# A change to a kernel

A Trainium2 kernel in raw Bass. Each change is traced through the code before it is run; then its result is given, and at the end why.

## The inputs

The reference program's inputs, by name, type and shape:

~~~text
x: float32 [64, 128, 256]
ctx_1024: float32 [64, 128, 256]
mask_BxS2_ik0: int32 [64, 128]
mask_BxS2_bk0: bool [64, 128]
L0_attn_in_proj_w: float32 [1312, 256]
L0_attn_conv_w: float32 [512, 1, 4]
L0_attn_conv_b: float32 [512]
L0_attn_A_log: float32 [32]
L0_attn_Dp: float32 [32]
L0_attn_dt_bias: float32 [32]
L0_attn_norm_w: float32 [512]
L0_attn_out_proj_w: float32 [256, 512]
L0_xattn_Wq: float32 [256, 256]
L0_xattn_bq: float32 [256]
L0_xattn_Wk: float32 [256, 256]
L0_xattn_bk: float32 [256]
L0_xattn_Wv: float32 [256, 256]
L0_xattn_bv: float32 [256]
L0_ffn_Wr: float32 [256, 16]
L0_ffn_Wg: float32 [16, 256, 128]
L0_ffn_Wu: float32 [16, 256, 128]
L0_ffn_Wd: float32 [16, 128, 256]
L0_ffn_Sg: float32 [256, 256]
L0_ffn_Su: float32 [256, 256]
L0_ffn_Sd: float32 [256, 256]
L1_attn_w_qkv: float32 [256, 768]
L1_attn_w_proj: float32 [256, 256]
L1_xattn_ln_x_w: float32 [256]
L1_xattn_ln_x_b: float32 [256]
L1_xattn_ln_l_w: float32 [256]
L1_xattn_ln_l_b: float32 [256]
L1_xattn_Wq: float32 [256, 512]
L1_xattn_Wkv: float32 [256, 1024]
L1_xattn_q_scale: float32 [64]
L1_xattn_k_scale: float32 [64]
L1_xattn_Wo: float32 [512, 256]
L1_xattn_ln_o_w: float32 [256]
L1_xattn_ln_o_b: float32 [256]
L1_ffn_weight: float32 [256, 256]
~~~

## The kernel

This version passes the check below. Parts that the changes do not touch are left out, as marked.

~~~python
from contextlib import ExitStack
import numpy as np
import concourse.bass as bass
from concourse import mybir
F32 = mybir.dt.float32
BF16 = mybir.dt.bfloat16
F16 = mybir.dt.float16
I32 = mybir.dt.int32
U32 = mybir.dt.uint32
U8 = mybir.dt.uint8
ACT = mybir.ActivationFunctionType
ALU = mybir.AluOpType
AX = mybir.AxisListType
NB, T, D = 64, 128, 256
P = 128
DC = D // P
DI, NH, HP, NS, NCONV = 512, 32, 16, 128, 4
IC = DI // P
AH, AW = 16, 16
NG = AH // 4
NE, FF, FS = 16, 128, 256
NBLK = NE + FS // FF
XH, XW = 8, 64
LN_EPS, RMS_EPS, L2_EPS, Q_EPS = 1e-5, 1e-5, 1e-12, 1e-8
MASK0 = 10000.0
NEG = -1e30
ROUND = 1.5 * 2.0 ** 23
CHAIN0, CHAIN1 = 38, 19
PCHAIN0, PCHAIN1 = 3, 9
def two_layers(nc, x_d, ctx_d, m0_d, m1_d, w_in, conv_w, conv_b, a_log, d_p, dt_bias, norm_w, w_out,
               wq0, bq0, wk0, bk0, wv0, bv0, w_r, w_g, w_u, w_d, s_g, s_u, s_d, w_qkv, w_proj,
               lnx_w, lnx_b, lnl_w, lnl_b, wq1, wkv1, q_sc, k_sc, wo1, lno_w, lno_b, w_tern, out_d):
    with ExitStack() as ctx:
        def sb(name, shape, dt=F32):
            return ctx.enter_context(nc.sbuf_tensor(name, shape, dt))
        PER = {}
        SEM = {}
        BASE = {"out_done": 16}
        def sig(name, per=1):
            SEM[name] = ctx.enter_context(nc.semaphore(name))
            PER[name] = per
        def share(names):
            sig(names[0], len(names))
            for k, n in enumerate(names):
                SEM[n], PER[n], BASE[n] = SEM[names[0]], len(names), k
        def at(name, b, k=1):
            return b * PER[name] + k + BASE.get(name, 0)
        Win = sb("Win", [P, DC, 2 * DI + 2 * NS + NH])
        Wout = sb("Wout", [P, IC, D])
        Wq0 = sb("Wq0", [P, DC, D])
# ... lines 51 to 65 left out
        Wql = sb("Wql", [P, DC, XH * XW])
        Wkvl = sb("Wkvl", [P, DC, 2 * XH * XW])
        Wol = sb("Wol", [P, IC, D])
        Wtq = sb("Wtq", [P, DC, D], BF16)
        wscale = sb("wscale", [P, 4])
        convw = sb("convw", [P, IC, NCONV])
        convb = sb("convb", [P, IC])
        normw = sb("normw", [P, IC])
        Aneg = sb("Aneg", [P, NH])
        Dpb = sb("Dpb", [P, NH])
        dtb = sb("dtb", [P, NH])
        qks = sb("qks", [P, 2])
        lnx = sb("lnx", [P, 2, DC])
        lnl = sb("lnl", [P, 2, DC])
        lno = sb("lno", [P, 2, D])
        ident = sb("ident", [P, P])
        identb = sb("identb", [P, P], BF16)
        triu = sb("triu", [P, P])
        strict = sb("strict", [P, P])
        causal = sb("causal", [P, 4, P], BF16)
        ones = sb("ones", [P, P])
        onesb = sb("onesb", [1, P], BF16)
        iota = sb("iota", [P, NE])
        half_pow = sb("half_pow", [P, XH])
        eps = sb("eps", [P, 2])
        x = sb("x", [P, D])
        ctx0 = sb("ctx0", [P, D])
        mask0i = sb("mask0i", [1, T], I32)
        mrow = sb("mrow", [P, NG, T], F16)
        big0 = sb("big0", [P, 6144])
        xn0 = sb("xn0", [P, D])
        xT0 = sb("xT0", [P, DC, T])
# ... lines 98 to 101 left out
        th0 = sb("th0", [P, DI])
        xs2 = sb("xs2", [P, IC, T])
        bcT = sb("bcT", [P, 2, T])
        cbm = sb("cbm", [P, T])
        dts = sb("dts", [P, 8, NH])
        xdt = sb("xdt", [P, DI])
        ss0 = sb("ss0", [P, 4])
# ... lines 109 to 143 left out
        A = [ctx.enter_context(nc.psum_tensor(f"A{i}", [P, 512], F32)) for i in range(4)]
        B = [ctx.enter_context(nc.psum_tensor(f"B{i}", [P, 512], F32)) for i in range(4)]
        def cut(t, at, c):
            return t[:, at:at + c * P].rearrange("p (c t) -> p c t", c=c)
        Wt = cut(big0, 0, 2 * DC).rearrange("p (c h) t -> p c (h t)", c=DC)
        y2 = xc[:, :, :].rearrange("p c t -> p (c t)")
        sq0 = xs2[:, :, :].rearrange("p c t -> p (c t)")
        xD, yT, ctxT, o0, x2 = th0, cut(xdt, 0, IC), cut(gz, 0, DC), xn0, x1
        QT0, KT0 = cut(big0, 4096, NG), cut(big0, 4608, DC)
        thf, hg, hh, hT = (big0[:, 512 * k:512 * k + 512] for k in range(4))
        QT1, KT1 = qlT, klT[:, 0, :].rearrange("p (c t) -> p c t", c=DC)
        sq1, qn = big1[:, 2048:2560], big1[:, 512:1024]
        kn = big1[:, 1024:2048].rearrange("p (c n) -> p c n", c=2)
        olT, o1, oT1, lT, fo, xf = cut(big1, 512, IC), xn1, xT1, xT1, l5, l5
        R = big0[:, 0:4096].rearrange("p (h t) -> p h t", t=T)
        Ed = [big0[:, 4096 + 512 * i:4608 + 512 * i].rearrange("p (h t) -> p h t", t=T) for i in range(2)]
        Mh = [big0[:, 5120 + 512 * i:5632 + 512 * i].rearrange("p (h t) -> p h t", t=T) for i in range(2)]
        Yt = big0[:, 0:1024]
        S0 = big0[:, 0:2048].rearrange("p (j g k) -> p j g k", j=4, g=NG)
        PT0 = big0[:, 2048:4096].rearrange("p (j g q) -> p j g q", j=4, g=NG)
        S1 = big1[:, 0:2048].rearrange("p (j g k) -> p j g k", j=4, g=NG)
        PT1 = big1[:, 2048:4096].rearrange("p (j g q) -> p j g q", j=4, g=NG)
        for n, per in (("x_in", 16), ("ctx0_in", 16), ("mask0_in", 16), ("ctx1_in", 16), ("mask1_in", 16), ("out_done", 16)):
            sig(n, per)
        for LNS in (("ln1", "ln2", "ln3"), ("ln4", "lnc", "ln5", "ln6", "lno", "ln7")):
            for what in ("var", "rstd", "xn"):
                share([f"{n}_{what}" for n in LNS])
            for what in ("Tps", "T"):
                share([f"{n}_{what}" for n in LNS if n not in ("ln5", "lno", "ln7")])
        for n, per in (("ip", 3), ("bcT", 1), ("xpad", 1), ("tz", 1), ("dt_abs", 1), ("dt_pre", 1),
                       ("dt_exp", 1), ("a", 1), ("R", 4), ("conv", 1), ("conv_th", 1), ("xs2", 1), ("CB", 1),
                       ("cbm", 1), ("xsT", 1), ("xdt", 1), ("arg", 8), ("E", 8), ("M", 8), ("Yk", 8), ("Yt", 2), ("Yb", 2), ("y2", 1), ("ss", 1),
                       ("rms", 1), ("yg", 1), ("yTps", 1), ("yT", 1), ("mamba", 1), ("x1", 1),
                       ("ctxTps", 1), ("ctxT", 1), ("mrow", 1), ("qk0", 3), ("q0c", 1), ("k0c", 1), ("v0c", 1), ("S0", 4), ("S0max", 4), ("P0", 4),
                       ("PT0ps", 4), ("PT0v", 2), ("PT0s", 2), ("PV0", 2), ("OT0", 1), ("x2", 1),
                       ("rout", 1), ("rmax", 1), ("rexp", 1), ("cw", 1), ("gu", 10), ("gth", 5), ("hh", 5),
                       ("hTps", 5), ("hT", 5), ("down", 1), ("x3", 1)):
            sig(n, per)
        for n, per in (("qk1", 3), ("q1c", 1), ("k1c", 1), ("v1c", 1), ("S1", 4), ("S1max", 4), ("P1", 4), ("PT1ps", 4), ("PT1v", 2), ("PT1s", 2), ("PV1", 2), ("OT1", 1),
                       ("o1", 1), ("oT1ps", 1), ("oT1", 1), ("proj1", 1), ("x4", 1), ("mrow1", 1),
# ... lines 184 to 193 left out
        for n in ("passed_SP", "passed_DVE", "passed_Pool"):
            sig(n)
        for n in ("w_in", "pads", "consts", "dve_setup", "act_setup", "pe_setup"):
            sig(n, 0)
        steps = {"dve0": 0, "dve1": 0, "pool0": 0, "pool1": 0}
        def link(eng, name, b, ins, bare=False):
            if name in steps:
                steps[name] += 1
            ins.then_inc(SEM[name], 1)
            eng.wait_ge(SEM[name], at(name, b, steps.get(name, 1)))
            if bare:
                eng.sem_inc(SEM[f"passed_{eng.engine.name}"], 1)
        def weave(gen0, gen1, order=None):
            gens = (gen0, gen1)
            come_to = [next(g, None) if g else None for g in gens]
            for layer, name in order or ORDER:
                while come_to[layer] == name:
                    come_to[layer] = next(gens[layer], None)
            assert come_to == [None, None], come_to
            for n in ("dve0", "dve1", "pool0", "pool1"):
                assert steps[n] in (0, PER[n]), (n, steps[n])
                steps[n] = 0
        def program(eng, first, layer0, layer1):
            weave(first(0), None, [(0, "ln1"), (0, "ln1a"), (0, "ln1n")])
            weave(layer0(0, 1), None)
            with eng.Fori(0, NB - 2) as i:
                weave(layer0(i + 1, i + 2), layer1(i))
            weave(layer0(NB - 1, None), layer1(NB - 2))
            weave(None, layer1(NB - 1))
        WOVEN = """
# ... lines 224 to 231 left out
        ORDER = [(k % 2, step) for k, run in enumerate(WOVEN.split("|")) for step in run.split()]
        Pl = big1[:, 0:2048].rearrange("p (k n) -> p k n", k=4)
        PTl = big1[:, 2048:4096].rearrange("p (k n) -> p k n", k=4)
        BANKS_DONE = (0, 2, 1, 3)
        def head_at(k, i):
            return 2 * (2 * (k % 2) + i) + k // 2
# ... lines 238 to 242 left out
            def load(dst, src, slow=False):
                nonlocal n_w
                sp.dma_start(dst, src, allow_slow_non_contiguous=slow).then_inc(SEM["w_in"], 16)
                n_w += 16
            def chunks(dst, src):
                load(dst[:, :, :], src.rearrange("(c p) n -> p c n", p=P))
# ... lines 249 to 288 left out
            def in0(b, first=False):
                if not first:
                    sp.wait_ge(SEM["x1"], at("x1", b, 0))
                sp.dma_start(x[:, :], x_d[bass.ds(b, 1)].rearrange("a p d -> (a p) d")).then_inc(SEM["x_in"], 16)
                if not first:
                    sp.wait_ge(SEM["ctxTps"], at("ctxTps", b, 0))
                sp.dma_start(ctx0[:, :], ctx_d[bass.ds(b, 1)].rearrange("a p d -> (a p) d")).then_inc(SEM["ctx0_in"], 16)
                if not first:
                    sp.wait_ge(SEM["mrow"], at("mrow", b, 0))
                sp.dma_start(mask0i[:, :], m0_d[bass.ds(b, 1), :]).then_inc(SEM["mask0_in"], 16)
            def in1(b, first=False):
                if not first:
                    sp.wait_ge(SEM["lnc_xn"], at("lnc_xn", b - 1))
                sp.dma_start(ctx1[:, :], ctx_d[bass.ds(b, 1)].rearrange("a p d -> (a p) d")).then_inc(SEM["ctx1_in"], 16)
                if not first:
                    sp.wait_ge(SEM["mrow1"], at("mrow1", b, 0))
                    sp.sem_inc(SEM["passed_SP"], 1)
                sp.dma_start(mask1i[:, :], m1_d[bass.ds(b, 1), :]).then_inc(SEM["mask1_in"], 16)
            def out1(b):
                sp.wait_ge(SEM["x6"], at("x6", b))
                sp.dma_start(out_d[bass.ds(b, 1)].rearrange("a p d -> (a p) d"), x6[:, :]).then_inc(SEM["out_done"], 16)
# ... lines 310 to 321 left out
        def _(pool):
# ... lines 323 to 329 left out
            g.memset(half_pow[:], -0.5)
            g.memset(eps[:, 0:1], LN_EPS)
            g.memset(eps[:, 1:2], 16.0 * RMS_EPS)
            g.memset(cw[:], 0.5)
            g.memset(onesb[:], 1.0)
            g.memset(causal[:], 0.0)
            g.memset(ident[:], 0.0)
            g.memset(identb[:], 0.0)
            g.memset(triu[:], 1.0)
            g.memset(strict[:], 1.0)
            g.memset(ones[:], 1.0).then_inc(SEM["pads"], 1)
            pool.wait_ge(SEM["pads"], 1)
            g.affine_select(out=ident[:, :], in_=ident[:, :], compare_op=ALU.not_equal, fill=1.0, base=0,
                            pattern=[[-1, P]], channel_multiplier=1)
            g.affine_select(out=identb[:, :], in_=identb[:, :], compare_op=ALU.not_equal, fill=1.0, base=0,
                            pattern=[[-1, P]], channel_multiplier=1)
            g.affine_select(out=triu[:, :], in_=triu[:, :], compare_op=ALU.is_ge, fill=0.0, base=0,
                            pattern=[[1, P]], channel_multiplier=-1)
            g.affine_select(out=strict[:, :], in_=strict[:, :], compare_op=ALU.is_gt, fill=0.0, base=0,
                            pattern=[[-1, P]], channel_multiplier=1)
            g.affine_select(out=causal[:, :, :], in_=causal[:, :, :], compare_op=ALU.is_ge, fill=NEG, base=0,
                            pattern=[[0, 4], [-1, P]], channel_multiplier=1)
            g.iota(iota[:, :], pattern=[[1, NE]], base=0, channel_multiplier=0,
                   allow_small_or_imprecise_dtypes=True).then_inc(SEM["consts"], 1)
            def rstd(n, mv, b, c):
                pool.wait_ge(SEM[f"{n}_var"], at(f"{n}_var", b))
                link(pool, c, b, g.tensor_tensor(mv[:, 2:3], mv[:, 1:2], eps[:, 0:1], ALU.add))
                g.tensor_tensor(mv[:, 3:4], mv[:, 2:3], half_pow[:, 0:1], ALU.pow).then_inc(SEM[f"{n}_rstd"], 1)
            def first(b):
                yield "ln1"
                rstd("ln1", mv0, b, "ln1_eps")
            def layer0(b, following):
                yield "cv1"
                pool.wait_ge(SEM["a"], at("a", b))
                for k in range(4):
                    h = slice(8 * k, 8 * k + 8)
                    g.tensor_tensor(R[:, h, :], triu[:, :].unsqueeze(1).broadcast_to([P, 8, T]),
                                    dts[:, 7, h].unsqueeze(2).broadcast_to([P, 8, T]), ALU.mult).then_inc(SEM["R"], 1)
                yield "y1"
                pool.wait_ge(SEM["ss"], at("ss", b))
                link(pool, "pool0", b, g.tensor_tensor(ss0[:, 1:2], ss0[:, 0:1], eps[:, 1:2], ALU.add))
                g.tensor_tensor(ss0[:, 2:3], ss0[:, 1:2], half_pow[:, 0:1], ALU.pow).then_inc(SEM["rms"], 1)
                yield "ln2"
                rstd("ln2", mv0, b, "pool0")
                yield "ln3"
                rstd("ln3", mv0, b, "pool0")
                if following is not None:
                    yield from first(following)
            def layer1(b):
# ... lines 379 to 382 left out
                def unit(k):
                    yield f"lq{k}"
                    pool.wait_ge(SEM["latss"], at("latss", b, k + 1))
                    link(pool, "pool1", b, g.tensor_tensor(l2[:, k, :], l2[:, k, :], half_pow[:, :], ALU.pow), bare=True)
                    g.tensor_scalar(l2[:, k, :], l2[:, k, :], 1.0 / L2_EPS, None, ALU.min).then_inc(SEM["latr"], 1)
                yield from unit(0)
                yield "ln5"
                rstd("ln5", mv1, b, "pool1")
                yield "ln6"
                rstd("ln6", mv1, b, "pool1")
                pool.wait_ge(SEM["ln5_xn"], at("ln5_xn", b))
                g.tensor_tensor(x4[:, :], x4[:, :], lno[:, 1, :], ALU.add).then_inc(SEM["x4b"], 1)
                yield from unit(1)
# ... lines 396 to 398 left out
                yield "ln7"
                rstd("ln7", mv1, b, "pool1")
            program(pool, first, layer0, layer1)
        @block.vector
        def _(dve):
            v = nc.vector
            dve.wait_ge(SEM["w_in"], loads[0])
            dve.wait_ge(SEM["consts"], 1)
            v.memset(x6[:], 0.0).then_inc(SEM["out_done"], 16)
            for c in range(IC):
                v.tensor_scalar(Wout[:, c, :], Wout[:, c, :], normw[:, c:c + 1], None, ALU.mult)
            dve.wait_ge(SEM["act_setup"], 1)
            v.tensor_scalar(Aneg[:, :], Aneg[:, :], -1.0, None, ALU.mult)
            for k in range(2):
                v.tensor_reduce(par[:, k:k + 1], ident[:, :].rearrange("p (a s w) -> p a s w", s=2, w=AW)[:, :, k, :], AX.XY, ALU.add)
            v.tensor_scalar(qks[:, 0:1], qks[:, 0:1], qks[:, 1:2], None, ALU.mult)
            v.tensor_reduce(wscale[:, 0:1], Wt[:, :, :], AX.XY, ALU.add, apply_absolute_value=True).then_inc(SEM["dve_setup"], 1)
            dve.wait_ge(SEM["pe_setup"], 1)
            dve.wait_ge(SEM["dve_setup"], 1)
            v.tensor_scalar(par[:, :], par[:, :], AW ** -0.5, None, ALU.mult)
            v.memset(mask_w[0:1, :], MASK0)
            v.tensor_scalar(wscale[:, 1:2], A[0][:, 0:1], 1.0 / (D * D), Q_EPS, ALU.mult, ALU.add).then_inc(SEM["dve_setup"], 1)
# ... lines 421 to 428 left out
            dve.wait_ge(SEM["dve_setup"], 5)
            v.tensor_scalar(Wtq[:, :, :], Wt[:, :, :], 1.0, -1.0, ALU.min, ALU.max)
            v.tensor_scalar(wscale[:, 3:4], wscale[:, 1:2], 1.0 / 127.0, None, ALU.mult).then_inc(SEM["dve_setup"], 1)
            dve.wait_ge(SEM["dve_setup"], 6)
            def norm(n, src, dst, st, mv, c, b, then):
                link(dve, c, b, v.bn_stats(st[:, :], src), bare=True)
                v.bn_aggr(mv[:, 0:2], st[:, :]).then_inc(SEM[f"{n}_var"], 1)
                yield then
                dve.wait_ge(SEM[f"{n}_rstd"], at(f"{n}_rstd", b))
                v.tensor_scalar(dst[:, :], src, mv[:, 0:1], mv[:, 3:4], ALU.subtract, ALU.mult).then_inc(SEM[f"{n}_xn"], 1)
            def scores(b, banks, S, mx, n):
                for j in range(4):
                    yield f"m{j}"
                    dve.wait_ge(SEM[f"S{n}"], at(f"S{n}", b, j + 1))
                    pj = banks[j][:, :].rearrange("p (g k) -> p g k", g=NG)
                    largest = v.tensor_reduce(mx[:, 4 * j:4 * j + 4], pj, AX.X, ALU.max, negate=True)
                    if j < 2:
                        link(dve, f"dve{n}", b, largest)
                        v.tensor_tensor(S[:, j, :, :], pj, mx[:, 4 * j:4 * j + 4].unsqueeze(2).broadcast_to([P, NG, T]),
                                        ALU.add).then_inc(SEM[f"S{n}max"], 1)
                    else:
                        largest.then_inc(SEM[f"S{n}max"], 1)
            def evac(b, banks, PT, n):
                for j in (0, 2):
                    yield f"t{j}"
                    dve.wait_ge(SEM[f"PT{n}ps"], at(f"PT{n}ps", b, j + 1))
                    v.tensor_copy(PT[:, j, :, :], banks[j][:, :].rearrange("p (g q) -> p g q", g=NG)).then_inc(SEM[f"PT{n}v"], 1)
            def headout(b, bank, rc, o, c):
                pv = bank[:, :].rearrange("p (h w) -> p h w", w=32)
                link(dve, c, b, v.reciprocal(rc[:, :].unsqueeze(2), pv[:, :, AW:AW + 1]))
                return v.tensor_tensor(o[:, :].rearrange("p (h w) -> p h w", w=AW), pv[:, :, 0:AW],
                                       rc[:, :].unsqueeze(2).broadcast_to([P, AH, AW]), ALU.mult)
            def first(b):
                yield "ln1"
                dve.wait_ge(SEM["x_in"], at("x_in", b, 16))
                yield from norm("ln1", x[:, :], xn0, st0, mv0, "ln1_st", b, "ln1a")
            def layer0(b, following):
                L = lambda ins, bare=False: link(dve, "dve0", b, ins, bare)
                yield "ip2"
                dve.wait_ge(SEM["ip"], at("ip", b, 2))
                v.tensor_tensor(dts[:, 0, :], A[3][:, 2 * T:2 * T + NH], dtb[:, :], ALU.add).then_inc(SEM["dt_pre"], 1)
                yield "ip3"
                dve.wait_ge(SEM["dt_exp"], at("dt_exp", b))
                u, s, s2, q = dts[:, 1, :], dts[:, 2, :], dts[:, 3, :], dts[:, 4, :]
                L(v.tensor_scalar(dts[:, 5, :], u, 2.0, None, ALU.add))
                L(v.reciprocal(dts[:, 5, :], dts[:, 5, :]))
                L(v.tensor_tensor(s, u, dts[:, 5, :], ALU.mult))
                L(v.tensor_tensor(s2, s, s, ALU.mult))
                L(v.tensor_scalar(q, s2, 1.0 / 15, None, ALU.mult))
                for k in (13, 11, 9, 7, 5, 3):
                    L(v.scalar_tensor_tensor(q, q, 1.0 / k, s2, ALU.add, ALU.mult))
                L(v.scalar_tensor_tensor(q, q, 1.0, s, ALU.add, ALU.mult))
                L(v.tensor_scalar(dts[:, 0, :], dts[:, 0, :], 0.0, None, ALU.max))
                L(v.scalar_tensor_tensor(dts[:, 6, :], q, 2.0, dts[:, 0, :], ALU.mult, ALU.add))
                v.tensor_tensor(dts[:, 7, :], dts[:, 6, :], Aneg[:, :], ALU.mult).then_inc(SEM["a"], 1)
                yield "cv1"
                dve.wait_ge(SEM["xpad"], at("xpad", b))
                for k in range(NCONV):
                    for c in range(IC):
                        src, wk = xpad[:, c, k:k + T], convw[:, c, k:k + 1]
                        if k == 0:
                            last = v.tensor_scalar(xc[:, c, :], src, wk, convb[:, c:c + 1], ALU.mult, ALU.add)
                        else:
                            last = v.scalar_tensor_tensor(xc[:, c, :], src, wk, xc[:, c, :], ALU.mult, ALU.add)
                    if k < NCONV - 1:
                        L(last)
                    else:
                        last.then_inc(SEM["conv"], 1)
                yield "cv2"
                dve.wait_ge(SEM["CB"], at("CB", b))
                v.tensor_tensor(cbm[:, :], A[0][:, 0:T], triu[:, :], ALU.mult).then_inc(SEM["cbm"], 1)
                dve.wait_ge(SEM["conv_th"], at("conv_th", b))
                v.scalar_tensor_tensor(xs2[:, :, :].rearrange("p c t -> p (c t)"), th0[:, :], 1.0,
                                       xc[:, :, :].rearrange("p c t -> p (c t)"), ALU.add, ALU.mult).then_inc(SEM["xs2"], 1)
                yield "cv3"
                dve.wait_ge(SEM["xsT"], at("xsT", b))
                heads = lambda t: t.rearrange("p (h w) -> p h w", w=HP)
                wide = lambda t: t.unsqueeze(2).broadcast_to([P, NH, HP])
                v.tensor_tensor(heads(xdt[:, :]), heads(A[1][:, :]), wide(dts[:, 6, :]), ALU.mult)
                v.tensor_tensor(heads(xD[:, :]), heads(A[1][:, :]), wide(Dpb[:, :]), ALU.mult).then_inc(SEM["xdt"], 1)
                for k in range(8):
                    yield f"ssd{k + 1}"
                    dve.wait_ge(SEM["E"], at("E", b, k + 1))
                    if k >= 2:
                        dve.wait_ge(SEM["Yk"], at("Yk", b, k - 1))
                    v.tensor_tensor(Mh[k % 2], Ed[k % 2], cbm[:, :].unsqueeze(1).broadcast_to([P, 4, T]),
                                    ALU.mult).then_inc(SEM["M"], 1)
                    if k == 0:
                        dve.wait_ge(SEM["tz"], at("tz", b))
                        v.scalar_tensor_tensor(gz[:, :], tz[:, :], 1.0, A[2][:, :], ALU.add, ALU.mult)
                yield "y1"
                for half in range(2):
                    dve.wait_ge(SEM["Yb"], at("Yb", b, half + 1))
                    o = slice(half * DI // 2, (half + 1) * DI // 2)
                    last = v.tensor_tensor(heads(y2[:, o]), A[1 + half][:, :].rearrange("p (h w) -> p h w", w=32)[:, :, 0:HP],
                                           heads(xD[:, o]), ALU.add)
# ... lines 525 to 527 left out
                dve.wait_ge(SEM["mask0_in"], at("mask0_in", b, 16))
                v.tensor_scalar(mrow[0:1, :, :], mask0i[:, :].unsqueeze(1).broadcast_to([1, NG, T]), 1.0, -1.0,
                                ALU.mult, ALU.add).then_inc(SEM["mrow"], 1)
                yield "y3h"
# ... lines 532 to 539 left out
                v.tensor_tensor(KT0[:, :, :], A[3][:, 0:D].rearrange("p (c k) -> p c k", c=DC),
                                bqk0[:, 1, :].unsqueeze(2).broadcast_to([P, DC, T]), ALU.add).then_inc(SEM["k0c"], 1)
                yield "qk3"
                dve.wait_ge(SEM["qk0"], at("qk0", b, 3))
# ... lines 544 to 555 left out
                dve.wait_ge(SEM["rout"], at("rout", b))
                v.tensor_reduce(rt[:, 0, 0:1], A[2][:, 0:NE], AX.X, ALU.max, negate=True).then_inc(SEM["rmax"], 1)
                yield "g0"
                dve.wait_ge(SEM["rexp"], at("rexp", b))
# ... lines 560 to 597 left out
            def layer1(b):
                L = lambda ins: link(dve, "dve1", b, ins)
# ... lines 600 to 619 left out
                def unit(k):
                    yield f"lq{k}"
                    dve.wait_ge(SEM["latsq"], at("latsq", b, k + 1))
                    v.tensor_reduce(l2[:, k, :], heads(sq1[:, :]), AX.X, ALU.add).then_inc(SEM["latss"], 1)
                    yield f"ln{k}u"
                    dve.wait_ge(SEM["latr"], at("latr", b, k + 1))
                    v.tensor_tensor(heads(dst[k]), heads((B[3], B[0], B[1])[k][:, :]), l2[:, k, :].unsqueeze(2).broadcast_to([P, XH, XW]),
                                    ALU.mult).then_inc(SEM["latn"], 1)
# ... lines 628 to 685 left out
        def _(act):
            s = nc.scalar
            act.wait_ge(SEM["w_in"], loads[0])
            s.activation(Aneg[:, :], Aneg[:, :], ACT.Exp).then_inc(SEM["act_setup"], 1)
            act.wait_ge(SEM["dve_setup"], 6)
            def copyT(n, bank, dst, b, wb=None):
                act.wait_ge(SEM[f"{n}_Tps"], at(f"{n}_Tps", b))
                pt = bank[:, 0:DC * T].rearrange("p (c t) -> p c t", c=DC)
                if wb is None:
                    s.activation(dst[:, :, :], pt, ACT.Copy).then_inc(SEM[f"{n}_T"], 1)
                else:
                    for c in range(DC):
                        last = s.activation(dst[:, c, :], pt[:, c, :], ACT.Identity, bias=wb[:, 1, c:c + 1], scale=wb[:, 0, c:c + 1])
                    last.then_inc(SEM[f"{n}_T"], 1)
            def attention(b, banks, QT, V, S, PT, mx, n):
# ... lines 701 to 710 left out
                else:
# ... lines 712 to 717 left out
                    act.wait_ge(SEM["qk1"], at("qk1", b, 3))
                    s.activation(V[:, :, 0:AW], banks[1][:, 0:D].rearrange("p (h w) -> p h w", w=AW), ACT.Copy).then_inc(SEM["v1c"], 1)
                for j in range(4):
                    yield f"m{j}"
# ... lines 722 to 729 left out
                for j in (1, 3):
                    yield f"t{j}"
                    act.wait_ge(SEM[f"PT{n}ps"], at(f"PT{n}ps", b, j + 1))
                    s.activation(PT[:, j, :, :], banks[j][:, :].rearrange("p (g q) -> p g q", g=NG), ACT.Copy).then_inc(SEM[f"PT{n}s"], 1)
                yield "pv3"
                act.wait_ge(SEM[f"PV{n}"], at(f"PV{n}", b))
                s.activation(S[:, 0, :, :], banks[0][:, :].rearrange("p (g q) -> p g q", g=NG), ACT.Copy).then_inc(SEM[f"OT{n}"], 1)
            def first(b):
                yield "ln1n"
                copyT("ln1", A[0], xT0, b)
            def layer0(b, following):
                yield "ip1"
                act.wait_ge(SEM["ip"], at("ip", b))
                s.activation(xpad[:, :, NCONV - 1:], A[1][:, :].rearrange("p (c t) -> p c t", c=IC), ACT.Copy).then_inc(SEM["xpad"], 1)
                yield "ip2"
                act.wait_ge(SEM["dt_pre"], at("dt_pre", b))
                s.activation(dts[:, 1, :], dts[:, 0, :], ACT.Abs).then_inc(SEM["dt_abs"], 1)
                s.activation(bcT[:, :, :], A[3][:, 0:2 * T].rearrange("p (c t) -> p c t", c=2), ACT.Copy).then_inc(SEM["bcT"], 1)
                act.wait_ge(SEM["dt_abs"], at("dt_abs", b))
                s.activation(dts[:, 1, :], dts[:, 1, :], ACT.Exp, scale=-1.0).then_inc(SEM["dt_exp"], 1)
                yield "ip3h"
                act.wait_ge(SEM["ip"], at("ip", b, 3))
                s.activation(tz[:, :], A[2][:, :], ACT.Tanh, scale=0.5).then_inc(SEM["tz"], 1)
                yield "cv2"
                act.wait_ge(SEM["conv"], at("conv", b))
                s.activation(th0[:, :], xc[:, :, :].rearrange("p c t -> p (c t)"), ACT.Tanh, scale=0.5).then_inc(SEM["conv_th"], 1)
                for k in range(8):
                    yield f"ssd{k}"
                    act.wait_ge(SEM["arg"], at("arg", b, k + 1))
                    if k >= 2:
                        act.wait_ge(SEM["M"], at("M", b, k - 1))
                    s.activation(Ed[k % 2], (A[0], A[3])[k % 2][:, :].rearrange("p (h t) -> p h t", t=T),
                                 ACT.Exp).then_inc(SEM["E"], 1)
                    if k == 5:
                        act.wait_ge(SEM["Yk"], at("Yk", b, 4))
                        s.activation(Yt[:, 0:512], A[1][:, :], ACT.Copy).then_inc(SEM["Yt"], 1)
                yield "ssd8"
                act.wait_ge(SEM["Yk"], at("Yk", b, 8))
                s.activation(Yt[:, 512:1024], A[2][:, :], ACT.Copy).then_inc(SEM["Yt"], 1)
                yield "y1"
                act.wait_ge(SEM["y2"], at("y2", b))
                s.activation(sq0[:, :], y2[:, :], ACT.Square, scale=2.0 * DI ** -0.5, accum_out=ss0[:, 0:1]).then_inc(SEM["ss"], 1)
                yield "y2"
                act.wait_ge(SEM["yTps"], at("yTps", b))
                s.activation(yT[:, :, :], A[0][:, :].rearrange("p (c t) -> p c t", c=IC), ACT.Copy).then_inc(SEM["yT"], 1)
                yield "ln2"
                act.wait_ge(SEM["ctxTps"], at("ctxTps", b))
                s.activation(ctxT[:, :, :], A[1][:, 0:DC * T].rearrange("p (c t) -> p c t", c=DC), ACT.Copy).then_inc(SEM["ctxT"], 1)
                yield "ln2n"
                copyT("ln2", A[0], xT0, b)
                yield from attention(b, A, QT0, V0, S0, PT0, mx0, 0)
                yield "ln3n"
                copyT("ln3", A[1], xT0, b)
                yield "r1"
                act.wait_ge(SEM["rmax"], at("rmax", b))
                s.activation(rt[:, 1, :], A[2][:, 0:NE], ACT.Exp, bias=rt[:, 0, 0:1], accum_out=rt[:, 0, 1:2]).then_inc(SEM["rexp"], 1)
                for k in range(5):
                    n = 4 if k < 4 else 2
                    yield f"g{k}h"
                    act.wait_ge(SEM["gu"], at("gu", b, 2 * k + 1))
                    if k >= 1:
                        act.wait_ge(SEM["hh"], at("hh", b, k))
                    s.activation(thf[:, 0:n * FF], A[0][:, 0:n * FF], ACT.Tanh, scale=0.5).then_inc(SEM["gth"], 1)
                    if k == 4 and following is not None:
                        yield from first(following)
                    yield f"e{k + 1}"
                    act.wait_ge(SEM["hTps"], at("hTps", b, k + 1))
                    s.activation(hT[:, 0:n * FF], A[2][:, 0:n * FF], ACT.Copy).then_inc(SEM["hT"], 1)
            def layer1(b):
                yield "ln4n"
                copyT("ln4", B[0], xT1, b)
                def square(k):
                    yield f"lq{k}"
                    act.wait_ge(SEM["lat"], at("lat", b, (1, 3, 4)[k]))
                    if k:
                        act.wait_ge(SEM["latss"], at("latss", b, k))
                    s.activation(sq1[:, :], (B[3], B[0], B[1])[k][:, :], ACT.Square).then_inc(SEM["latsq"], 1)
# ... lines 807 to 809 left out
                act.wait_ge(SEM["lat"], at("lat", b, 2))
                s.activation(Vl[:, 0, :], B[2][:, :], ACT.Copy).then_inc(SEM["Vl"], 1)
                yield "oT"
                act.wait_ge(SEM["oT1ps"], at("oT1ps", b))
                s.activation(oT1[:, :, :], B[1][:, 0:DC * T].rearrange("p (c t) -> p c t", c=DC), ACT.Copy).then_inc(SEM["oT1"], 1)
                yield "ln6n"
                copyT("ln6", B[1], lT, b, lnl)
# ... lines 817 to 819 left out
                act.wait_ge(SEM["lat"], at("lat", b, 5))
                s.activation(Vl[:, 1, :], B[2][:, :], ACT.Copy).then_inc(SEM["Vl"], 1)
                for k, (bank, dst) in enumerate(((B[3], klT[:, :, 0:T]), (B[0], qlT[:, :, :]), (B[1], klT[:, :, T:2 * T]))):
                    yield f"lT{k}"
                    act.wait_ge(SEM["qlTps"], at("qlTps", b, k + 1))
                    src = bank[:, :].rearrange("p (m t) -> p m t", m=4)
                    if k == 1:
                        s.activation(dst, src, ACT.Copy, scale=qks[:, 0:1]).then_inc(SEM["qlT"], 1)
                    else:
                        s.activation(dst, src, ACT.Copy).then_inc(SEM["qlT"], 1)
                yield "lP0"
                act.wait_ge(SEM["mxl"], at("mxl", b))
# ... lines 832 to 839 left out
                for k in (1, 3):
                    yield f"lt{k}"
                    act.wait_ge(SEM["PTlps"], at("PTlps", b, k + 1))
                    s.activation(PTl[:, k, :], B[k][:, :], ACT.Copy).then_inc(SEM["PTls"], 1)
                yield "lo"
                act.wait_ge(SEM["PVl"], at("PVl", b))
                s.activation(olT[:, :, :], B[0][:, :].rearrange("p (c t) -> p c t", c=IC), ACT.Copy).then_inc(SEM["olT"], 1)
                yield "aT"
                act.wait_ge(SEM["aqTps"], at("aqTps", b))
                s.activation(aqT[:, :, :], B[3][:, 0:T].bitcast(BF16).rearrange("p (c t) -> p c t", c=DC), ACT.Copy).then_inc(SEM["aqT"], 1)
            program(act, first, layer0, layer1)
        @block.tensor
        def _(pe):
            mm = nc.tensor.matmul
            pe.wait_ge(SEM["dve_setup"], 1)
            pe.wait_ge(SEM["consts"], 1)
            mm(A[0][:, 0:1], ones[:, :], wscale[:, 0:1], start=True, stop=True).then_inc(SEM["pe_setup"], 1)
            pe.wait_ge(SEM["dve_setup"], 6)
            def dot(out, lhs, rhs, n=DC):
                for c in range(n):
                    last = mm(out, lhs(c), rhs(c), start=c == 0, stop=c == n - 1)
                return last
            def dot_halves(step, out, lhs, rhs, n=DC):
                for c in range(n):
                    if c == n // 2:
                        yield f"{step}h"
                    last = mm(out, lhs(c), rhs(c), start=c == 0, stop=c == n - 1)
                return last
            def transposes(out, src, n):
                for c in range(n):
                    last = nc.tensor.transpose(out[:, c * P:(c + 1) * P], src[:, c * P:(c + 1) * P], ident[:, :])
                return last
            def lnT(n, src, bank, b):
                pe.wait_ge(SEM[f"{n}_xn"], at(f"{n}_xn", b))
                transposes(bank, src, DC).then_inc(SEM[f"{n}_Tps"], 1)
            def attention(b, banks, QT, KT, V, S, PT, n, causal_, meanwhile=()):
# ... lines 876 to 888 left out
                for g in range(NG):
                    if g:
                        yield f"S{g}"
                    for j in range(4):
                        r = slice(32 * j, 32 * j + 32)
                        last = mm(banks[j][:, g * T:(g + 1) * T], QT[r, g, :], KT[r, g // 2, :], start=False, stop=g == NG - 1)
                        if g == NG - 1:
                            last.then_inc(SEM[f"S{n}"], 1)
# ... lines 897 to 903 left out
                for j in range(4):
# ... lines 905 to 908 left out
                    for g in range(NG):
                        h = 8 * (g // 2) + 2 * j + g % 2
                        last = mm(banks[0][32 * (h % 4):32 * (h % 4) + AW + 1, h // 4 * T:(h // 4 + 1) * T], V[:, h, :], PT[:, j, g, :], start=True, stop=True)
                last.then_inc(SEM[f"PV{n}"], 1)
                yield from meanwhile
                yield "ot"
                pe.wait_ge(SEM[f"OT{n}"], at(f"OT{n}", b))
                transposes(banks[1], S[:, 0, :, :].rearrange("p g q -> p (g q)"), NG).then_inc(SEM[f"PV{n}"], 1)
            def arg(b, k):
                pe.wait_ge(SEM["R"], at("R", b, k // 2 + 1))
                if k >= 2:
                    pe.wait_ge(SEM["E"], at("E", b, k - 1))
                mm((A[0], A[3])[k % 2][:, :], strict[:, :], R[:, 4 * k:4 * k + 4, :], start=True, stop=True).then_inc(SEM["arg"], 1)
            def heads(bank, W, src):
                for k in range(DC):
                    last = dot(bank[:, k * T:(k + 1) * T], lambda c: W[:, c, k * P:(k + 1) * P], lambda c: src[:, c, :])
                return last
            def gate_up(b, k):
                cols = slice(4 * k * FF, min(4 * (k + 1), NBLK) * FF)
                n = cols.stop - cols.start
                if k >= 1:
                    pe.wait_ge(SEM["hh"], at("hh", b, k))
                last = yield from dot_halves(f"g{k}", A[0][:, 0:n], lambda c: xT0[:, c, :], lambda c: Wg[:, c, cols])
                last.then_inc(SEM["gu"], 1)
                yield f"u{k}"
                last = yield from dot_halves(f"u{k}", A[1][:, 0:n], lambda c: xT0[:, c, :], lambda c: Wu[:, c, cols])
                last.then_inc(SEM["gu"], 1)
            def first(b):
                yield "ln1n"
                lnT("ln1", xn0, A[0], b)
            def layer0(b, following):
                tok = lambda c: xT0[:, c, :]
                yield "ip1"
                pe.wait_ge(SEM["ln1_T"], at("ln1_T", b))
                for k in range(IC):
                    if k == 2:
                        yield "ip1b"
                    last = dot(A[1][:, k * T:(k + 1) * T], lambda c: Win[:, c, k * P:(k + 1) * P], tok)
                last.then_inc(SEM["ip"], 1)
                yield "ip2"
                if not isinstance(b, int) or b > 0:
                    pe.wait_ge(SEM["x3"], at("x3", b, 0))
                dot(A[3][:, 2 * T:2 * T + NH], tok, lambda c: Win[:, c, 2 * DI + 2 * NS:])
                for k in range(2):
                    last = dot(A[3][:, k * T:(k + 1) * T], lambda c: Win[:, c, 2 * DI + k * NS:2 * DI + (k + 1) * NS], tok)
                last.then_inc(SEM["ip"], 1)
                yield "ip3"
                last = yield from dot_halves("ip3", A[2][:, :], tok, lambda c: Win[:, c, DI:2 * DI])
                last.then_inc(SEM["ip"], 1)
                yield "cv1"
                pe.wait_ge(SEM["bcT"], at("bcT", b))
                mm(A[0][:, 0:T], bcT[:, 0, :], bcT[:, 1, :], start=True, stop=True).then_inc(SEM["CB"], 1)
                yield "cv3"
                pe.wait_ge(SEM["xs2"], at("xs2", b))
                transposes(A[1], xs2[:, :, :].rearrange("p c t -> p (c t)"), IC).then_inc(SEM["xsT"], 1)
                yield "ssd0"
                pe.wait_ge(SEM["cbm"], at("cbm", b))
                arg(b, 0)
                arg(b, 1)
                pe.wait_ge(SEM["xdt"], at("xdt", b))
                for k in range(8):
                    yield f"ssd{k + 1}"
                    if k < 6:
                        arg(b, k + 2)
                    pe.wait_ge(SEM["M"], at("M", b, k + 1))
                    for i in range(4):
                        h = 4 * k + i
                        last = mm(A[1 + k // 4][32 * i:32 * i + HP, (k % 4) * T:(k % 4 + 1) * T], xdt[:, h * HP:(h + 1) * HP], Mh[k % 2][:, i, :],
                                  start=True, stop=True)
                    last.then_inc(SEM["Yk"], 1)
                    if k in (5, 7):
                        if k == 7:
                            yield "y0"
                        half = k // 7
# ... lines 983 to 988 left out
                pe.wait_ge(SEM["yT"], at("yT", b))
                last = yield from dot_halves("y3", A[3][:, 0:D], lambda c: yT[:, c, :], lambda c: Wout[:, c, :], IC)
                last.then_inc(SEM["mamba"], 1)
                yield "ln2"
# ... lines 993 to 1002 left out
                yield "qk3"
                dot(A[1][:, 0:D], lambda c: ctxT[:, c, :], lambda c: Wv0[:, c, :]).then_inc(SEM["qk0"], 1)
                yield from attention(b, A, QT0, KT0, V0, S0, PT0, 0, False)
                yield "ln3n"
                lnT("ln3", xn0, A[1], b)
                yield "r1"
                pe.wait_ge(SEM["ln3_T"], at("ln3_T", b))
                dot(A[2][:, 0:NE], tok, lambda c: Wr[:, c, :]).then_inc(SEM["rout"], 1)
                yield "g0"
                yield from gate_up(b, 0)
# ... lines 1013 to 1035 left out
            def layer1(b):
# ... lines 1037 to 1045 left out
                yield "qk3"
                dot(B[1][:, 0:D], lambda c: xT1[:, c, :], lambda c: Wv1[:, c, :]).then_inc(SEM["qk1"], 1)
                KV = XH * XW
                lat = lambda c: lT[:, c, :]
                con = lambda c: cT[:, c, :]
                def context_keys():
                    yield "la1"
                    pe.wait_ge(SEM["lnc_T"], at("lnc_T", b))
                    last = yield from dot_halves("la1", B[3][:, :], con, lambda c: Wkvl[:, c, 0:KV])
                    last.then_inc(SEM["lat"], 1)
# ... lines 1056 to 1063 left out
                pe.wait_ge(SEM["oT1"], at("oT1", b))
                dot(B[0][:, 0:D], lambda c: oT1[:, c, :], lambda c: Wp1[:, c, :]).then_inc(SEM["proj1"], 1)
                yield "ln6n"
                lnT("ln6", xn1, B[1], b)
# ... lines 1068 to 1122 left out
                pe.wait_ge(SEM["aqT"], at("aqT", b))
                dot(B[2][:, D:2 * D], lambda c: aqT[:, c, :], lambda c: Wtq[:, c, :]).then_inc(SEM["tern"], 1)
            program(pe, first, layer0, layer1)
_INS = ['x', 'ctx_1024', 'mask_BxS2_ik0', 'mask_BxS2_bk0', 'L0_attn_in_proj_w', 'L0_attn_conv_w', 'L0_attn_conv_b',
# ... lines 1127 to 1131 left out
_TRANSPOSED = ('L0_attn_in_proj_w', 'L0_attn_out_proj_w', 'L0_xattn_Wq', 'L0_xattn_Wk', 'L0_xattn_Wv', 'L1_ffn_weight')
def kernel(**inputs):
# ... lines 1134 to 1139 left out
    for name in _INS:
# ... lines 1141 to 1147 left out
        args.append(nc.dram_tensor(f"in_{name}_dram", a.shape, _mybir.dt.from_np(a.dtype), kind="ExternalInput").ap())
    args.append(nc.dram_tensor("out_0_dram", (NB, T, D), F32, kind="ExternalOutput").ap())
# ... lines 1150 to 1153 left out
~~~

## The check

Each version is built for the chip and then run in the instruction-level simulator with its race detector on. The run must end, and the outputs must be finite and agree with the reference within bounds. A version can fail by a data race, a semaphore race, a deadlock, NaN or inf, wrong values, a read of memory that it has not written, or a refusal by the build. The simulator fills memory that was never written with NaN and refuses most reads of bytes that still belong to an earlier tile. The race detector takes semaphore waits and drains, with what follows from them, as order. Queue order serves between TensorE's matmuls and transposes, except in the row-tile case below; on another engine it does not order a compute instruction's write after an earlier compute instruction's read, whatever the distance. It also counts as data races, when nothing orders them, two engines on one PSUM bank and 32-partition quadrant, reads included; two matmuls from different row tiles of one tiling mode into one bank and quadrant; and two Pool instructions in which different Q7 cores both read or both write the same 16 partitions, the cores being counted from each operand's start partition. A wait on an engine's compute instruction covers its earlier compute instructions. Most reads of SBUF or PSUM bytes last written under another tensor's name are refused, padding included.

## Change 1, to the kernel above

~~~diff
--- before.py
+++ after.py
@@ -24,6 +24,7 @@
 LN_EPS, RMS_EPS, L2_EPS, Q_EPS = 1e-5, 1e-5, 1e-12, 1e-8
 MASK0 = 10000.0
 NEG = -1e30
+BLOCKED = -30000.0
 ROUND = 1.5 * 2.0 ** 23
 CHAIN0, CHAIN1 = 38, 19
 PCHAIN0, PCHAIN1 = 3, 9
@@ -72,6 +73,7 @@
         convb = sb("convb", [P, IC])
         normw = sb("normw", [P, IC])
         Aneg = sb("Aneg", [P, NH])
+        Apos = sb("Apos", [P, NH])
         Dpb = sb("Dpb", [P, NH])
         dtb = sb("dtb", [P, NH])
         qks = sb("qks", [P, 2])
@@ -81,7 +83,8 @@
         ident = sb("ident", [P, P])
         identb = sb("identb", [P, P], BF16)
         triu = sb("triu", [P, P])
-        strict = sb("strict", [P, P])
+        aGL = sb("aGL", [P, 2, P])
+        pick = sb("pick", [P, 8])
         causal = sb("causal", [P, 4, P], BF16)
         ones = sb("ones", [P, P])
         onesb = sb("onesb", [1, P], BF16)
@@ -155,7 +158,9 @@
         sq1, qn = big1[:, 2048:2560], big1[:, 512:1024]
         kn = big1[:, 1024:2048].rearrange("p (c n) -> p c n", c=2)
         olT, o1, oT1, lT, fo, xf = cut(big1, 512, IC), xn1, xT1, xT1, l5, l5
-        R = big0[:, 0:4096].rearrange("p (h t) -> p h t", t=T)
+        R = big0[:, 0:8 * T].rearrange("p (h t) -> p h t", t=T)
+        GL = big0[:, 8 * T:10 * T].rearrange("p (k t) -> p k t", k=2)
+        spread = lambda k: aGL[:, k, :].rearrange("p (i r) -> p i r", i=4)[:, :, 8 * k:8 * k + 8].rearrange("p i (u j) -> p u i j", u=2)
         Ed = [big0[:, 4096 + 512 * i:4608 + 512 * i].rearrange("p (h t) -> p h t", t=T) for i in range(2)]
         Mh = [big0[:, 5120 + 512 * i:5632 + 512 * i].rearrange("p (h t) -> p h t", t=T) for i in range(2)]
         Yt = big0[:, 0:1024]
@@ -171,7 +176,7 @@
             for what in ("Tps", "T"):
                 share([f"{n}_{what}" for n in LNS if n not in ("ln5", "lno", "ln7")])
         for n, per in (("ip", 3), ("bcT", 1), ("xpad", 1), ("tz", 1), ("dt_abs", 1), ("dt_pre", 1),
-                       ("dt_exp", 1), ("a", 1), ("R", 4), ("conv", 1), ("conv_th", 1), ("xs2", 1), ("CB", 1),
+                       ("dt_exp", 1), ("a", 1), ("GLps", 1), ("GL", 1), ("R", 1), ("conv", 1), ("conv_th", 1), ("xs2", 1), ("CB", 1),
                        ("cbm", 1), ("xsT", 1), ("xdt", 1), ("arg", 8), ("E", 8), ("M", 8), ("Yk", 8), ("Yt", 2), ("Yb", 2), ("y2", 1), ("ss", 1),
                        ("rms", 1), ("yg", 1), ("yTps", 1), ("yT", 1), ("mamba", 1), ("x1", 1),
                        ("ctxTps", 1), ("ctxT", 1), ("mrow", 1), ("qk0", 3), ("q0c", 1), ("k0c", 1), ("v0c", 1), ("S0", 4), ("S0max", 4), ("P0", 4),
@@ -336,7 +341,8 @@
             g.memset(ident[:], 0.0)
             g.memset(identb[:], 0.0)
             g.memset(triu[:], 1.0)
-            g.memset(strict[:], 1.0)
+            g.memset(aGL[:], 0.0)
+            g.memset(pick[:], 0.0)
             g.memset(ones[:], 1.0).then_inc(SEM["pads"], 1)
             pool.wait_ge(SEM["pads"], 1)
             g.affine_select(out=ident[:, :], in_=ident[:, :], compare_op=ALU.not_equal, fill=1.0, base=0,
@@ -345,8 +351,19 @@
                             pattern=[[-1, P]], channel_multiplier=1)
             g.affine_select(out=triu[:, :], in_=triu[:, :], compare_op=ALU.is_ge, fill=0.0, base=0,
                             pattern=[[1, P]], channel_multiplier=-1)
-            g.affine_select(out=strict[:, :], in_=strict[:, :], compare_op=ALU.is_gt, fill=0.0, base=0,
-                            pattern=[[-1, P]], channel_multiplier=1)
+            rows = aGL[:, :, :].rearrange("p k (i r) -> p k i r", i=4)
+            for k in range(2):
+                g.memset(rows[0:1, k, :, 8 - 8 * k:16 - 8 * k], 1.0)
+            for c in range(3):
+                here, after = slice(32 * c, 32 * c + 1), slice(32 * c + 32, 32 * c + 33)
+                g.memset(rows[here, 0, :, 16 + c:17 + c], 1.0)
+                g.memset(rows[after, 0, :, 16 + c:17 + c], -1.0)
+                g.memset(rows[after, 1, :, 16 + c:17 + c], BLOCKED)
+            picked = [(32 * i + 8 * k, -1) for i in range(4) for k in range(2)] + [(32 * i + 16 + c, 0) for i in range(4) for c in range(3)]
+            for n, (row, step) in enumerate(picked):
+                g.affine_select(out=pick[:, :], in_=pick[:, :], compare_op=ALU.not_equal, fill=1.0, base=-row,
+                                pattern=[[step, 8]], channel_multiplier=1).then_inc(SEM["pads"], 1)
+                pool.wait_ge(SEM["pads"], n + 2)
             g.affine_select(out=causal[:, :, :], in_=causal[:, :, :], compare_op=ALU.is_ge, fill=NEG, base=0,
                             pattern=[[0, 4], [-1, P]], channel_multiplier=1)
             g.iota(iota[:, :], pattern=[[1, NE]], base=0, channel_multiplier=0,
@@ -360,11 +377,9 @@
                 rstd("ln1", mv0, b, "ln1_eps")
             def layer0(b, following):
                 yield "cv1"
-                pool.wait_ge(SEM["a"], at("a", b))
-                for k in range(4):
-                    h = slice(8 * k, 8 * k + 8)
-                    g.tensor_tensor(R[:, h, :], triu[:, :].unsqueeze(1).broadcast_to([P, 8, T]),
-                                    dts[:, 7, h].unsqueeze(2).broadcast_to([P, 8, T]), ALU.mult).then_inc(SEM["R"], 1)
+                pool.wait_ge(SEM["GL"], at("GL", b))
+                g.tensor_tensor(R[:, :, :], GL[:, 0, :].unsqueeze(1).broadcast_to([P, 8, T]),
+                                pick[:, :].unsqueeze(2).broadcast_to([P, 8, T]), ALU.mult).then_inc(SEM["R"], 1)
                 yield "y1"
                 pool.wait_ge(SEM["ss"], at("ss", b))
                 link(pool, "pool0", b, g.tensor_tensor(ss0[:, 1:2], ss0[:, 0:1], eps[:, 1:2], ALU.add))
@@ -408,6 +423,7 @@
             for c in range(IC):
                 v.tensor_scalar(Wout[:, c, :], Wout[:, c, :], normw[:, c:c + 1], None, ALU.mult)
             dve.wait_ge(SEM["act_setup"], 1)
+            v.tensor_scalar(Apos[:, :], Aneg[:, :], 1.0, None, ALU.mult)
             v.tensor_scalar(Aneg[:, :], Aneg[:, :], -1.0, None, ALU.mult)
             for k in range(2):
                 v.tensor_reduce(par[:, k:k + 1], ident[:, :].rearrange("p (a s w) -> p a s w", s=2, w=AW)[:, :, k, :], AX.XY, ALU.add)
@@ -480,7 +496,9 @@
                 L(v.scalar_tensor_tensor(q, q, 1.0, s, ALU.add, ALU.mult))
                 L(v.tensor_scalar(dts[:, 0, :], dts[:, 0, :], 0.0, None, ALU.max))
                 L(v.scalar_tensor_tensor(dts[:, 6, :], q, 2.0, dts[:, 0, :], ALU.mult, ALU.add))
-                v.tensor_tensor(dts[:, 7, :], dts[:, 6, :], Aneg[:, :], ALU.mult).then_inc(SEM["a"], 1)
+                by_strip = lambda t: t.rearrange("p (u i j) -> p u i j", u=2, i=4)
+                v.tensor_tensor(spread(0), by_strip(dts[:, 6, :]), by_strip(Aneg[:, :]), ALU.mult)
+                v.tensor_tensor(spread(1), by_strip(dts[:, 6, :]), by_strip(Apos[:, :]), ALU.mult).then_inc(SEM["a"], 1)
                 yield "cv1"
                 dve.wait_ge(SEM["xpad"], at("xpad", b))
                 for k in range(NCONV):
@@ -511,8 +529,8 @@
                     dve.wait_ge(SEM["E"], at("E", b, k + 1))
                     if k >= 2:
                         dve.wait_ge(SEM["Yk"], at("Yk", b, k - 1))
-                    v.tensor_tensor(Mh[k % 2], Ed[k % 2], cbm[:, :].unsqueeze(1).broadcast_to([P, 4, T]),
-                                    ALU.mult).then_inc(SEM["M"], 1)
+                    v.scalar_tensor_tensor(Mh[k % 2], Ed[k % 2], 1.0, cbm[:, :].unsqueeze(1).broadcast_to([P, 4, T]),
+                                           ALU.min, ALU.mult).then_inc(SEM["M"], 1)
                     if k == 0:
                         dve.wait_ge(SEM["tz"], at("tz", b))
                         v.scalar_tensor_tensor(gz[:, :], tz[:, :], 1.0, A[2][:, :], ALU.add, ALU.mult)
@@ -750,6 +768,9 @@
                 yield "ip3h"
                 act.wait_ge(SEM["ip"], at("ip", b, 3))
                 s.activation(tz[:, :], A[2][:, :], ACT.Tanh, scale=0.5).then_inc(SEM["tz"], 1)
+                yield "cv1"
+                act.wait_ge(SEM["GLps"], at("GLps", b))
+                s.activation(GL, A[3][:, 0:2 * T].rearrange("p (k t) -> p k t", k=2), ACT.Copy).then_inc(SEM["GL"], 1)
                 yield "cv2"
                 act.wait_ge(SEM["conv"], at("conv", b))
                 s.activation(th0[:, :], xc[:, :, :].rearrange("p c t -> p (c t)"), ACT.Tanh, scale=0.5).then_inc(SEM["conv_th"], 1)
@@ -915,10 +936,11 @@
                 pe.wait_ge(SEM[f"OT{n}"], at(f"OT{n}", b))
                 transposes(banks[1], S[:, 0, :, :].rearrange("p g q -> p (g q)"), NG).then_inc(SEM[f"PV{n}"], 1)
             def arg(b, k):
-                pe.wait_ge(SEM["R"], at("R", b, k // 2 + 1))
+                pe.wait_ge(SEM["R"], at("R", b))
                 if k >= 2:
                     pe.wait_ge(SEM["E"], at("E", b, k - 1))
-                mm((A[0], A[3])[k % 2][:, :], strict[:, :], R[:, 4 * k:4 * k + 4, :], start=True, stop=True).then_inc(SEM["arg"], 1)
+                rows, u = slice(32 * (k % 4), 32 * (k % 4) + 19), k // 4
+                mm((A[0], A[3])[k % 2][:, :], GL[rows, 1, :], R[rows, 4 * u:4 * u + 4, :], start=True, stop=True).then_inc(SEM["arg"], 1)
             def heads(bank, W, src):
                 for k in range(DC):
                     last = dot(bank[:, k * T:(k + 1) * T], lambda c: W[:, c, k * P:(k + 1) * P], lambda c: src[:, c, :])
@@ -958,6 +980,10 @@
                 yield "cv1"
                 pe.wait_ge(SEM["bcT"], at("bcT", b))
                 mm(A[0][:, 0:T], bcT[:, 0, :], bcT[:, 1, :], start=True, stop=True).then_inc(SEM["CB"], 1)
+                pe.wait_ge(SEM["a"], at("a", b))
+                for k in range(2):
+                    last = mm(A[3][:, k * T:(k + 1) * T], aGL[:, k, :], triu[:, :], start=True, stop=True)
+                last.then_inc(SEM["GLps"], 1)
                 yield "cv3"
                 pe.wait_ge(SEM["xs2"], at("xs2", b))
                 transposes(A[1], xs2[:, :, :].rearrange("p c t -> p (c t)"), IC).then_inc(SEM["xsT"], 1)
@@ -968,8 +994,9 @@
                 pe.wait_ge(SEM["xdt"], at("xdt", b))
                 for k in range(8):
                     yield f"ssd{k + 1}"
-                    if k < 6:
+                    if k in (0, 2, 4):
                         arg(b, k + 2)
+                        arg(b, k + 3)
                     pe.wait_ge(SEM["M"], at("M", b, k + 1))
                     for i in range(4):
                         h = 4 * k + i
~~~

### Trace

1. Hunks in order.
- `BLOCKED = -30000.0`; new SBUF tensors `Apos` [128,32], `aGL` [128,2,128], `pick` [128,8]; `strict` removed.
- `R` shrinks to `big0[:, 0:1024]`; `GL` is `big0[:, 1024:1280]`; `spread(k)` views `aGL[:, k, :]`.
- Semaphores `GLps`, `GL` added, `R` now 1 per trip.
- Pool setup: memsets of `aGL` and `pick`, single-partition memsets into `aGL`, 20 `affine_select` on `pick` linked through `pads`.
- Pool `cv1`: one multiply `GL[:,0]` by `pick` into `R`.
- DVE setup: `Apos` from `Aneg`, placed before the in-place negation.
- DVE `ip3`: two writes into `spread(0)`, `spread(1)`.
- DVE `ssd`: `min(Ed, 1) * cbm`.
- ACT `cv1`: copy of `A[3][:, 0:256]` into `GL`.
- PE `arg`: 19-row operands at partition `32*(k%4)`.
- PE `cv1`: two matmuls into `A[3]`.
- PE `ssd`: `arg` issued in pairs at k = 0, 2, 4.

2. DVE setup. The lines now run:
`dve.wait_ge(SEM["act_setup"], 1)`
`v.tensor_scalar(Apos[:, :], Aneg[:, :], 1.0, None, ALU.mult)` reads `Aneg`.
`v.tensor_scalar(Aneg[:, :], Aneg[:, :], -1.0, None, ALU.mult)` writes `Aneg`.
Is the write ordered after the read? The first instruction has no `then_inc`, and no wait or drain lies between the two. The wait on `act_setup` orders both after ACT's `Exp`, but not against each other. The check states that on an engine other than TensorE queue order does not order a write after an earlier read, at any distance. Before the change only one instruction touched `Aneg` here, so the pair is new. The unordered read and write cover the same 128 x 32 fp32 elements and occur on every schedule, during setup. By the check's wording this is a data race.

3. Pool setup. `g.memset(aGL[:], 0.0)` and `g.memset(pick[:], 0.0)` precede `g.memset(ones[:], 1.0).then_inc(SEM["pads"], 1)`; `pool.wait_ge(SEM["pads"], 1)` covers them. The later memsets touch:
- partition 0, k=0 columns 8..15 and k=1 columns 0..7 of each strip;
- partitions 0, 32, 64 for `here` and 32, 64, 96 for `after`, columns 16..18.

The bytes are disjoint: partition 32 gets column 16 from c=0 (`after`) and column 17 from c=1 (`here`). The detector also counts cores from each operand's start partition. A memset starting at partition 32 falls to core 0 by that count, while the 128-partition memset wrote partitions 32..47 of `aGL` through core 2. That pair is separated by the `pads` wait. Among the small memsets, all writes to a given partition group come from core 0. Whether the rule also spans different tensors, such as the unlinked `triu` select, is not settled by the check's wording, so this stays a possible second race at most. The `pick` chain waits for `n + 2`: n=0 gives 2, n=19 gives 21, matching one earlier increment plus n+1.

4. `spread`. Shape [P,4,8] rearranged to [P,2,4,4]; `by_strip` gives [P,2,4,4] with head h = 16u+4i+j. `arg(b,k)` takes strip `k%4` and u = `k//4`, so heads 4k+j: k=5 gives u=1, i=1, heads 20..23. These match `h = 4 * k + i` in the `Yk` matmuls. The DVE writes go to columns 0..7 (k=0) and 8..15 (k=1), disjoint from the Pool constants. The DVE's wait on `consts` covers the setup. For the next trip, the overwrite of `aGL` follows the previous trip's DVE wait on `E`, which follows `arg`, which follows the `GLps` matmuls on PE.

5. Values. `GL[:,0]` row r<8 holds the cumulative a[t], rows 8..15 hold 1, and row 16+c holds 1 for t in block c. `GL[:,1]` rows 0..7 hold 1, rows 8..15 hold minus the cumulative a[s], and row 16+c holds `BLOCKED` for s ≥ 32c+32. `pick` sets rows 32i+h and 32i+8+h for column h, and rows 16..18 for all columns. The product is cum[t] − cum[s], plus `BLOCKED` when s lies in a later block than t. For s>t inside one block the exponent is positive, a sum of at most 31 steps. Can `Exp` overflow there? That depends on the data; `ALU.min` with 1.0 clamps it before the multiply by `cbm`, but an inf in `Ed` remains possible on the way.

6. `A[3]` at `cv1`. Earlier readers are DVE (`dt_pre`) and ACT (`bcT`). PE waits on `bcT` and on `a`, which follows the DVE read, so both are covered. The two matmuls use `start=True` each with no accumulation, so the second clears bits only and leaves data intact. ACT's copy waits on `GLps`. The later write `arg(b, 1)` into `A[3]` waits on `R`, which follows `GL`, and that closes the overwrite.

7. `GL` and `R` in `big0`. Columns 0..1279 alias `thf`, `hg`, `hh` of the previous trip. The old `R` write came after `a`; the new writes come after `GLps`, which PE raises after waiting on `a`, so the same ordering is inherited. All views share the name `big0`. `Yt[:, 0:512]` is written at k=5 after `Yk` ≥ 4, raised in PE trip k=3. `arg` 4..7 read `R[rows, 4:8]`, columns 512..1023, which that write misses. `arg` 0..3 read columns 0..511 and were issued before that `Yk`. `Yt[:, 512:1024]` waits for `Yk` ≥ 8, after the last `arg`.

8. Row tiles. `arg` k uses row tile `k%4` and bank `(A[0], A[3])[k%2]`. Same-bank pairs are k−2 and k, from different row tiles; `pe.wait_ge(SEM["E"], at("E", b, k - 1))` covers ACT's read of `arg` k−2 and so that matmul. `arg` 0 follows the `cbm` wait for `A[0]`. The `Yk` matmuls write `A[1]` and `A[2]` only.

9. Pairing and deadlock. PE trip 0 issues `arg` 2 (needs E≥1) and `arg` 3 (E≥2); ACT k=0,1 need only `arg` 1 and 2 counts. Trip 2: `arg` 4 needs E≥3, so ACT k=2, needing M≥1; `arg` 5 needs E≥4, so ACT k=3, needing M≥2, from DVE k=1, which has no `Yk` wait. Trip 4: `arg` 7 needs E≥6, ACT k=5 needs M≥4, DVE k=3 needs Yk≥2, already raised in trip 1. Eight increments of `arg` remain per trip. The interleaving with layer 1 depends on `WOVEN`, which is left out; `cv1` is an existing step name on the other engines.

10. Weighing. The build meets no printed violation: SBUF growth is about 0.7 KiB per partition, and operand starts are 0, 32, 64, 96. The semaphore counts agree and the layer-0 chain resolves. By the check's wording the first and certain fault is step 2: the read of `Aneg` for `Apos` and the in-place negation right behind it on VectorE, with nothing ordering them, met in setup on every schedule. The Pool core question of step 3 and the overflow of step 5 are only possible, and the latter comes later. The forecast is a data race.

Verdict before the run: it fails with a data race (chance of passing: 7 in 100).

### Result

The version failed with a data race.

~~~text
RaceCondition: Serialization hazard (Pool instruction with Q7 core 2 writing SBUF partitions 32-47 then Pool instruction with Q7 core 0 writing SBUF partitions 32-47): the earlier instruction is Pool instruction #26 and engine Pool is only synchronized with Pool instructions through #22 when the current instruction issues; two Q7 cores both reading, or both writing, the same 16 SBUF partitions at the same time can corrupt data and hang the Pool engine (seen on trn2 hardware). Make the Pool engine wait for the earlier instruction's completion before it issues the current one.
Earlier instruction:
I-192 :  PL TensorScalarAffineSelect out=[dt.float32@triu_set:[[128, 128], [1, 128]]] in=[R[Pool_zero], dt.float32@triu_set:[[128, 128], [1, 128]]] base=0 pattern=[[1, 128]] channel_multiplier=-1 compare_op=AluOpType.is_ge fill_value=nan 
Current instruction:
I-196 :  PL Memset out=[dt.float32@aGL_set+8208:[[256, 1], [32, 4]]] mode=Const constant=3212836864 
~~~

## Trying a fix

The message settles what step 3 left open: the rule spans tensors. Pool instruction #26, the `triu` select, writes partitions 32-47 through core 2. The current memset starts at `aGL_set+8208`, which is 32 * 256 + 16, partition 32, column 16, so core 0 writes there. It is the added -1.0 memset of `rows[after, 0, ...]` with c = 0. The only wait, `pads` at 1, reaches #22. The first full-height `pick` select repeats the clash in reverse behind the small memsets. This repair puts a completed wait on each side of those memsets, which among themselves all use core 0. Separately, step 2's unordered read and overwrite of `Aneg` can be mended too: `Apos` can be formed after the existing `dve_setup` wait.

~~~diff
--- before.py
+++ after.py
@@ -351,5 +351,6 @@
                             pattern=[[-1, P]], channel_multiplier=1)
             g.affine_select(out=triu[:, :], in_=triu[:, :], compare_op=ALU.is_ge, fill=0.0, base=0,
-                            pattern=[[1, P]], channel_multiplier=-1)
+                            pattern=[[1, P]], channel_multiplier=-1).then_inc(SEM["pads"], 1)
+            pool.wait_ge(SEM["pads"], 2)
             rows = aGL[:, :, :].rearrange("p k (i r) -> p k i r", i=4)
             for k in range(2):
@@ -359,10 +360,12 @@
                 g.memset(rows[here, 0, :, 16 + c:17 + c], 1.0)
                 g.memset(rows[after, 0, :, 16 + c:17 + c], -1.0)
-                g.memset(rows[after, 1, :, 16 + c:17 + c], BLOCKED)
+                last = g.memset(rows[after, 1, :, 16 + c:17 + c], BLOCKED)
+            last.then_inc(SEM["pads"], 1)
+            pool.wait_ge(SEM["pads"], 3)
             picked = [(32 * i + 8 * k, -1) for i in range(4) for k in range(2)] + [(32 * i + 16 + c, 0) for i in range(4) for c in range(3)]
             for n, (row, step) in enumerate(picked):
                 g.affine_select(out=pick[:, :], in_=pick[:, :], compare_op=ALU.not_equal, fill=1.0, base=-row,
                                 pattern=[[step, 8]], channel_multiplier=1).then_inc(SEM["pads"], 1)
-                pool.wait_ge(SEM["pads"], n + 2)
+                pool.wait_ge(SEM["pads"], n + 4)
             g.affine_select(out=causal[:, :, :], in_=causal[:, :, :], compare_op=ALU.is_ge, fill=NEG, base=0,
                             pattern=[[0, 4], [-1, P]], channel_multiplier=1)
@@ -424,5 +427,4 @@
                 v.tensor_scalar(Wout[:, c, :], Wout[:, c, :], normw[:, c:c + 1], None, ALU.mult)
             dve.wait_ge(SEM["act_setup"], 1)
-            v.tensor_scalar(Apos[:, :], Aneg[:, :], 1.0, None, ALU.mult)
             v.tensor_scalar(Aneg[:, :], Aneg[:, :], -1.0, None, ALU.mult)
             for k in range(2):
@@ -432,4 +434,5 @@
             dve.wait_ge(SEM["pe_setup"], 1)
             dve.wait_ge(SEM["dve_setup"], 1)
+            v.tensor_scalar(Apos[:, :], Aneg[:, :], -1.0, None, ALU.mult)
             v.tensor_scalar(par[:, :], par[:, :], AW ** -0.5, None, ALU.mult)
             v.memset(mask_w[0:1, :], MASK0)
~~~

The waits at 2 and 3 separate full-height selects from single-partition memsets in both directions. The `pick` chain then starts at 4 and ends at 23, matching its increments. `Apos` reads the finished, negated `Aneg` after a wait and negates it back exactly. The remaining risk lies in parts the first run never reached: overflow of `Exp` inside a block, precision of the cumulative differences, and row-tile order. The recounted waits favour a pass. Chance of passing: 80 in 100.

The patched version passed the check.

The run shows that the reported clash is gone; it was not run on a chip. The wait at 2 cures that pair. `last.then_inc` stands behind the `c` loop, so it raises `pads` once, to 3, and the wait at 3 covers every small memset before the first `pick` select. The moved `Apos` line was not tested alone.

## Why change 1 failed

The check's rule goes by partitions, not tensors: with no completed wait or explicit drain between them, two Pool instructions may not write the same 16 partitions through different Q7 cores, counted from each operand's start partition. Before the change, the printed neighbours of the `triu` select all started at partition 0, so each group of 16 partitions stayed with one core. The message says that such pairs can corrupt data and hang the Pool engine, as seen on trn2 hardware.

The trace in hindsight. The verdict named the right kind of failure, but from another pair. Step 10's "first and certain fault is step 2" is false in its "first": VectorE waits on `consts`, which Pool raises at the end of its setup, so the Pool pair comes earlier; its "certain" rests on the check's wording alone. The check's wording does make step 2's pair a race, but no run shown reported it. The patched version also moved that read, so its pass does not show that the move was needed.

Step 3 came to the real pair, then left it as a possible second race at most, "not settled by the check's wording". That wording speaks of the same 16 partitions, not of tensors. Step 3 also did not compare the small memsets with the full-height `pick` select behind them.

By the rule that second pair needs a wait too, and the patch gives it one at 3. Both waits were added at once, so no run shown reported the second pair by itself.

The passing run shows that step 5's overflow, if it happens for these inputs, does not spoil the outputs. The run also settles step 9's reliance on the left-out `WOVEN`.

To carry over. When a change adds a Pool instruction whose operand starts at a partition other than 0, count its Q7 cores from that start and compare them with every earlier Pool instruction that no completed wait covers yet, and with those that follow before a wait covers the new one. Compare writes with writes and reads with reads, by 16-partition group and whatever the tensor, and recount the semaphore when increments are added before existing waits.
